# A change to a kernel

A Trainium2 kernel in raw Bass for eight cores. Each change is traced through the code before it is run; then its result is given, and at the end why.

## The inputs

From the reference program:

~~~python
kernel_name = 'mk_prb_d1_jaxref_1024_ab427d'
def setup_inputs(seed: int = 0):
    np.random.seed(seed)
    _w = jnp.asarray
    def _L0_attn_setup():
        import jax, jax.numpy as jnp
        import numpy as np
        import math
        D_MODEL = 1024
        EMB = 1024
        key = jax.random.key(seed)
        ks = jax.random.split(key, 9)
        s = 1.0 / math.sqrt(EMB)
        x = jax.random.normal(ks[0], (4, 2048, EMB), dtype=jnp.float32)
        W1 = jax.random.uniform(ks[1], (EMB, EMB), minval=-s, maxval=s)
        b1 = jax.random.uniform(ks[2], (EMB,), minval=-s, maxval=s)
        W2 = jax.random.uniform(ks[3], (EMB, EMB), minval=-s, maxval=s)
        b2 = jax.random.uniform(ks[4], (EMB,), minval=-s, maxval=s)
        W3 = jax.random.uniform(ks[5], (EMB, EMB), minval=-s, maxval=s)
        b3 = jax.random.uniform(ks[6], (EMB,), minval=-s, maxval=s)
        W4 = jax.random.uniform(ks[7], (EMB, EMB), minval=-s, maxval=s)
        b4 = jax.random.uniform(ks[8], (EMB,), minval=-s, maxval=s)
        return {'x': x, 'W1': W1, 'b1': b1, 'W2': W2, 'b2': b2, 'W3': W3, 'b3': b3, 'W4': W4, 'b4': b4}
    _L0_attn_in = _L0_attn_setup()
    def _L0_ffn_setup():
        import jax, jax.numpy as jnp
        import numpy as np
        OUT_FEATURES = 512
        IN_FEATURES = 512
        def _unfold_tt(G1, G2):
            W = jnp.einsum('abcd,cefg->abefdg', G1, G2)
            return W.reshape(OUT_FEATURES, IN_FEATURES)
        key = jax.random.key(seed)
        ks = jax.random.split(key, 5)
        std = np.sqrt(2.0 / IN_FEATURES).astype(np.float32)
        x = jax.random.normal(ks[0], (8, 4096, 2 * IN_FEATURES), dtype=jnp.float32)
        G1_R = jax.random.uniform(ks[1], (1, 32, 4, 32), jnp.float32, -std, std)
        G2_R = jax.random.uniform(ks[2], (4, 16, 1, 16), jnp.float32, -std, std)
        G1_I = jax.random.uniform(ks[3], (1, 32, 4, 32), jnp.float32, -std, std)
        G2_I = jax.random.uniform(ks[4], (4, 16, 1, 16), jnp.float32, -std, std)
        bias_real = jnp.zeros((OUT_FEATURES,), jnp.float32)
        bias_imag = jnp.zeros((OUT_FEATURES,), jnp.float32)
        return {'x': x, 'G1_R': G1_R, 'G2_R': G2_R, 'G1_I': G1_I, 'G2_I': G2_I, 'bias_real': bias_real, 'bias_imag': bias_imag}
    _L0_ffn_in = _L0_ffn_setup()
    _d = {
        "L0_attn_x": _L0_attn_in["x"],
        "L0_attn_W1": _L0_attn_in["W1"],
        "L0_attn_b1": _L0_attn_in["b1"],
        "L0_attn_W2": _L0_attn_in["W2"],
        "L0_attn_b2": _L0_attn_in["b2"],
        "L0_attn_W3": _L0_attn_in["W3"],
        "L0_attn_b3": _L0_attn_in["b3"],
        "L0_attn_W4": _L0_attn_in["W4"],
        "L0_attn_b4": _L0_attn_in["b4"],
        "L0_ffn_G1_R": _L0_ffn_in["G1_R"],
        "L0_ffn_G2_R": _L0_ffn_in["G2_R"],
        "L0_ffn_G1_I": _L0_ffn_in["G1_I"],
        "L0_ffn_G2_I": _L0_ffn_in["G2_I"],
        "L0_ffn_bias_real": _L0_ffn_in["bias_real"],
        "L0_ffn_bias_imag": _L0_ffn_in["bias_imag"],
    }
    _x0 = _d["L0_attn_x"]
    _d["L0_attn_x"] = jax.random.normal(jax.random.fold_in(jax.random.key(seed), 1), (8, 4096, 1024), dtype=_x0.dtype)
    del _x0
    return _d
~~~

## The kernel

This version passes the check below. Parts that the changes do not touch are left out, as marked.

~~~python
import numpy as np
import concourse.bass as bass
import concourse.mybir as mybir
from concourse.bass_utils import run_bass_kernel_spmd
from contextlib import ExitStack
F32 = mybir.dt.float32
BF16 = mybir.dt.bfloat16
AF = mybir.ActivationFunctionType
ALU = mybir.AluOpType
AX = mybir.AxisListType
D = 1024
NCORES = 8
SCALE = 0.03125
T = 4096
NT = T // 128
NTB = T // 512
NGRP = NT // 4
NP = NT // 2
NF1 = 28
AFOLD = 13
NPE = 8
def build_nc():
    nc = bass.Bass("TRN2", target_bir_lowering=False,
                   dynamic_dma_scratch_size=4096)
    x_d = nc.dram_tensor("x", [T, D], F32, kind="ExternalInput").ap()
    w1_d = nc.dram_tensor("W1", [D, D], F32, kind="ExternalInput").ap()
    b1_d = nc.dram_tensor("b1", [D], F32, kind="ExternalInput").ap()
    w2_d = nc.dram_tensor("W2", [D, D], F32, kind="ExternalInput").ap()
    b2_d = nc.dram_tensor("b2", [D], F32, kind="ExternalInput").ap()
    w3_d = nc.dram_tensor("W3", [D, D], F32, kind="ExternalInput").ap()
    b3_d = nc.dram_tensor("b3", [D], F32, kind="ExternalInput").ap()
    w4_d = nc.dram_tensor("W4", [D, D], F32, kind="ExternalInput").ap()
    b4_d = nc.dram_tensor("b4", [D], F32, kind="ExternalInput").ap()
    g1r_d = nc.dram_tensor("G1R", [1, 32, 4, 32], F32, kind="ExternalInput").ap()
    g2r_d = nc.dram_tensor("G2R", [4, 16, 1, 16], F32, kind="ExternalInput").ap()
    g1i_d = nc.dram_tensor("G1I", [1, 32, 4, 32], F32, kind="ExternalInput").ap()
    g2i_d = nc.dram_tensor("G2I", [4, 16, 1, 16], F32, kind="ExternalInput").ap()
    br_d = nc.dram_tensor("brl", [512], F32, kind="ExternalInput").ap()
    bi_d = nc.dram_tensor("bim", [512], F32, kind="ExternalInput").ap()
    out_d = nc.dram_tensor("out", [T, D], F32, kind="ExternalOutput").ap()
    y_d = nc.dram_tensor("y_scratch", [T, D], F32, kind="Internal").ap()
    q_d = nc.dram_tensor("q_scratch", [NGRP, 128, 4096], BF16, kind="Internal").ap()
    es = ExitStack()
    E = es.enter_context
    XT = E(nc.sbuf_tensor("XT", [128, 8, T], BF16))
    V = E(nc.sbuf_tensor("V", [128, NT, D], BF16))
    T1 = E(nc.sbuf_tensor("T1", [128, 16, 512], BF16))
    T2 = E(nc.sbuf_tensor("T2", [128, 16, 512], BF16))
    T4 = E(nc.sbuf_tensor("T4", [128, 16, 512], BF16))
    PT = E(nc.sbuf_tensor("PT", [128, 5, 16, 128], BF16))
    Et = E(nc.sbuf_tensor("Et", [128, 4096], BF16))
    gq = E(nc.sbuf_tensor("gq", [128, 2, 8, 128], BF16))
    y = E(nc.sbuf_tensor("y", [128, 2, D], F32))
    XS = E(nc.sbuf_tensor("XS", [128, 4, 128], BF16))
    XS2 = E(nc.sbuf_tensor("XS2", [128, 4, 128], BF16))
    b1c = E(nc.sbuf_tensor("b1c", [128, 8], BF16))
    cc = E(nc.sbuf_tensor("cc", [128, 9], F32))
    su = E(nc.sbuf_tensor("su", [128, 1], F32))
    rstd = E(nc.sbuf_tensor("rstd", [128, NT], F32))
    nmr = E(nc.sbuf_tensor("nmr", [128, NT], F32))
    c2 = E(nc.sbuf_tensor("c2", [128, NT], F32))
    rraw = E(nc.sbuf_tensor("rraw", [128, NT], F32))
    rrow = E(nc.sbuf_tensor("rrow", [128, NT], F32))
    mx8 = E(nc.sbuf_tensor("mx8", [128, 8], F32))
    mxv = E(nc.sbuf_tensor("mxv", [128, 1], F32))
    mxr = E(nc.sbuf_tensor("mxr", [128, 1], F32))
    ngm = E(nc.sbuf_tensor("ngm", [128, 2], F32))
    r4 = E(nc.sbuf_tensor("r4", [128, 2, 4], F32))
    fx = E(nc.sbuf_tensor("fx", [128, 1], F32))
    r2 = E(nc.sbuf_tensor("r2", [128, 2], F32))
    rsm = E(nc.sbuf_tensor("rsm", [128, 1], F32))
    rrv = E(nc.sbuf_tensor("rrv", [128, 2], F32))
    A = T4[:, :, :].rearrange("p k n -> p (k n)").rearrange("p (a n) -> p a n", a=8)
    W34 = T2[:, :, :].rearrange("p k n -> p (k n)").rearrange("p (a n) -> p a n", a=8)
    Wf = (PT[:, 2:5, :, :].rearrange("p s a n -> p (s a n)")
          .rearrange("p (q n) -> p q n", q=4))
    GT = (PT[:, 0:2, :, :].rearrange("p s a n -> p (s a n)")
          .rearrange("p (t c n) -> p t c n", t=4, c=8))
    gtflat = GT.rearrange("p t c n -> p (t c n)")
    GT7 = (T1[:, 0:8, :].rearrange("p k n -> p (k n)")
           .rearrange("p (t c n) -> p t c n", t=4, c=8))
    t1f = T1[:, :, :].rearrange("p k n -> p (k n)").bitcast(F32)
    cb = t1f[:, 2048:3072]
    ub = t1f[:, 3072:4096]
    xg = [t1f[:, 0:1024], t1f[:, 1024:2048], y[:, 0, :], Et[:, 2048:4096].bitcast(F32)]
    ylast = XT[:, 0, :].bitcast(F32).rearrange("p (h n) -> p h n", h=2)
    stage4 = [y[:, 0, :], y[:, 1, :], t1f[:, 0:1024], t1f[:, 1024:2048]]
    xsum = [XS, XS2]
    b4_in = y[:, 1, :]
# ... lines 90 to 123 left out
    ring = E(nc.psum_tensor("ring", [128, 2048], F32))
    po = E(nc.psum_tensor("po", [128, 1024], F32))
    pf = E(nc.psum_tensor("pf", [128, 1024], F32))
    bank = [ring[:, 512 * b:512 * (b + 1)] for b in range(4)]
    pt = [bank[b].bitcast(BF16).rearrange("p (j n) -> p j n", j=8) for b in range(2)]
    big = [po, pf]
    obank = [po[:, 0:512], po[:, 512:1024], pf[:, 0:512], pf[:, 512:1024]]
# ... lines 131 to 139 left out
    def sem(name):
        return E(nc.semaphore(name))
# ... lines 142 to 151 left out
    s_rraw, s_rrow = sem("rraw"), sem("rrow")
    s_add1, s_add2, s_add3 = sem("add1"), sem("add2"), sem("add3")
# ... lines 154 to 160 left out
    s_ln, s_rstd, s_w34e = sem("ln"), sem("rstd"), sem("w34e")
    s_vev, s_ae, s_gev, s_exp, s_f = sem("vev"), sem("ae"), sem("gev"), sem("exp"), sem("f")
    s_id, s_lnap, s_wsum, s_cba = sem("id"), sem("lnap"), sem("wsum"), sem("cba")
    s_xs, s_t1, s_t4 = sem("xs"), sem("t1"), sem("t4")
# ... lines 165 to 167 left out
    d_w2 = [sem(f"d_w2{k}") for k in range(4)]
    d_w1 = [sem(f"d_w1{k}") for k in range(4)]
    d_w4a = [sem(f"d_w4a{k}") for k in range(4)]
    d_w4b = sem("d_w4b")
    d_w3 = [sem(f"d_w3{k}") for k in range(8)]
    d_xg = [sem(f"d_xg{k}") for k in range(4)]
    d_xt = [sem("d_xt0"), sem("d_xt1")]
    d_xs = [sem(f"d_xs{k}") for k in range(4)]
    d_ys = [sem(f"d_ys{k}") for k in range(4)]
    d_qs = sem("d_qs")
    d_q = [sem("d_q0"), sem("d_q1")]
    d_p = [sem(f"d_p{k}") for k in range(4)]
    d_y = [sem("d_y0"), sem("d_y1")]
    d_out = [sem("d_out0"), sem("d_out1")]
    def step_groups(k):
        w2 = [("w2", k - 1)] if 1 <= k < 9 else []
        return ([("xn", k + 2)] if k + 2 < NPE else []) + w2
    groups = ([("w3", m) for m in range(8)] + [("xn", 0), ("xn", 1)]
              + [g for k in range(NT) for g in step_groups(k)])
    seq = {g: q for q, g in enumerate(groups)}
    def turned(k):
        if k < NPE:
            q = seq["xn", k]
            return s_pt[q % 2], q // 2 + 1
        return d_xt[k % 2], 16 * ((k - NPE) // 2 + 1)
    def rows(k):
        return slice(k * 128, (k + 1) * 128)
    def sb(i):
        return i % 4 if i < NF1 else i % 2
    def fills(i):
        return i // 4 + 1 if i < NF1 else NF1 // 4 + (i - NF1) // 2 + 1
    def stage(i):
        return stage4[sb(i)]
    def sync_program(e):
        for ri, g1 in enumerate((g1r_d, g1i_d)):
            e.dma_start(g1n[ri], bass.AP(g1.tensor, 0, [[32, 128], [1, 32]])
                        ).then_inc(d_g1[ri], 16)
        e.wait_ge(d_w4b, 16)
        for k in range(4):
            e.dma_start(xg[k], x_d[rows(k), :]).then_inc(d_xg[k], 16)
        for k in range(NT):
            e.wait_ge(s_lnap, k + 1)
            if k >= NPE:
                if k == 24:
                    e.wait_ge(s_am, 16)
                e.dma_start_transpose(XT[:, :, rows(k)], xnn[k % 2]).then_inc(d_xt[k % 2], 16)
            if k + 4 < NT:
                e.dma_start(xg[k % 4], x_d[rows(k + 4), :]).then_inc(d_xg[k % 4], 16)
            if k in (11, 13, 15, 17):
                p = (k - 11) // 2
# ... lines 218 to 226 left out
            elif k == 27:
# ... lines 228 to 230 left out
                e.dma_start(bias_in[:, 512:1024], bass.AP(bi_d.tensor, 0, [[0, 128], [1, 512]])
                            ).then_inc(d_bb, 16)
        def load_x(i):
            e.dma_start(stage(i), x_d[rows(i), :]).then_inc(d_xs[sb(i)], 16)
        def store_y(i):
            e.wait_ge(s_add3, i + 1)
            e.dma_start(y_d[rows(i), :], stage(i)).then_inc(d_ys[sb(i)], 16)
        def stored(i):
            e.wait_ge(d_ys[sb(i)], 16 * fills(i))
        def load_q(t):
            e.dma_start(gq[:, t % 2, :, :].rearrange("p c n -> p (c n)"),
                        q_d[t // 4][:, 1024 * (t % 4):1024 * (t % 4 + 1)]
                        ).then_inc(d_q[t % 2], 16)
        def load_y(t):
            dst = y if t < NT - 2 else ylast
            e.dma_start(dst[:, t % 2, :], y_d[rows(t), :]).then_inc(d_y[t % 2], 16)
        def turn_p(t, h):
            p, q = divmod(t, 2)
            e.wait_ge(s_nrm, 2 * t + h + 1)
            if p == 0:
                if q == 0:
                    e.wait_ge(d_qs, 16 * (NGRP - 1))
                else:
                    e.wait_ge(s_k3, NT)
            else:
                e.wait_ge(s_vp, 7 * (p - 1) + (3, 4, 5, 7)[2 * q + h])
            e.dma_start_transpose(PT[:, 2 * q + h, :, :], Et[:, 2048 * h:2048 * (h + 1)]
                                  ).then_inc(d_p[2 * q + h], 16)
        e.wait_ge(s_lnap, NT)
        load_x(0)
        load_x(2)
        load_x(3)
        e.wait_ge(s_cbe, 2)
        load_x(1)
        e.wait_ge(d_qs, 16)
        load_q(0)
        load_q(1)
        for i in range(NF1):
            store_y(i)
            if i >= 1 and i + 3 < NF1 + 2:
                stored(i - 1)
                load_x(i + 3)
        def store_out(t):
            src = y if t < NT - 2 else ylast
            e.dma_start(out_d[rows(t), :], src[:, t % 2, :]).then_inc(d_out[t % 2], 16)
        for p in range(NP):
            m = p - 1
            if m >= 1:
                e.wait_ge(d_out[0], 16 * m)
            if m >= 0:
                if m == 0:
                    stored(NT - 2)
                load_y(2 * m)
                if m >= 1:
                    e.wait_ge(s_yh, m)
                    store_out(2 * m - 1)
                    e.wait_ge(d_out[1], 16 * m)
                else:
                    stored(NT - 1)
                load_y(2 * m + 1)
            if p == 0:
                store_y(NF1)
                stored(NF1)
                load_x(NF1 + 2)
            e.wait_ge(s_smm, NTB * (2 * p) + NTB)
            if p + 1 < NP:
                load_q(2 * p + 2)
            if p == 0:
                store_y(NF1 + 1)
            turn_p(2 * p, 0)
            turn_p(2 * p, 1)
            if p == 0:
                stored(NF1 + 1)
                load_x(NF1 + 3)
                store_y(NF1 + 2)
            e.wait_ge(s_smm, NTB * (2 * p + 1) + NTB)
            if p + 1 < NP:
                load_q(2 * p + 3)
            else:
                load_y(NT - 2)
                load_y(NT - 1)
            if p == 0:
                store_y(NF1 + 3)
            if p == NP - 1:
                turn_p(2 * p + 1, 0)
                turn_p(2 * p + 1, 1)
            if m >= 0:
                e.wait_ge(s_yf, m + 1)
                store_out(2 * m)
            if p < NP - 1:
                turn_p(2 * p + 1, 0)
                turn_p(2 * p + 1, 1)
# ... lines 323 to 326 left out
        o = NT - 1
        e.dma_start(out_d[rows(o), 512:1024], ylast[:, 1, 512:1024]).then_inc(d_out[1], 16)
        e.wait_ge(s_yh, NP)
        e.dma_start(out_d[rows(o), 0:512], ylast[:, 1, 0:512]).then_inc(d_out[1], 16)
        e.wait_ge(d_out[0], 16 * NP)
        e.wait_ge(d_out[1], 16 * (NP + 1))
    def gpsimd_program(e):
        def load_pair(dst, src, k, done):
            e.dma_start(dst[:, 2 * k:2 * k + 2, :],
                        src[256 * k:256 * (k + 1), :]
                        .rearrange("(c p) n -> p c n", p=128)).then_inc(done, 16)
        def load_row(m):
            e.dma_start(W3raw[:, m, :], w3_d[rows(m), :]).then_inc(d_w3[m], 16)
        load_row(0)
        e.memset(ident[:, :], 0.0).then_inc(s_id, 1)
# ... lines 342 to 356 left out
        def ln_apply(k):
            e.wait_ge(s_nmr, k + 1)
            if k >= NPE + 2:
                e.wait_ge(d_xt[k % 2], 16 * ((k - NPE) // 2))
            elif k >= 2:
                e.wait_ge(s_xtp, k - 1)
            e.tensor_scalar(xnn[k % 2], xg[k % 4], rstd[:, k:k + 1], nmr[:, k:k + 1],
                            ALU.mult, ALU.add).then_inc(s_lnap, 1)
# ... lines 365 to 379 left out
        def x_sum(i):
            if i == 0:
                e.wait_ge(s_vmm, NT)
            elif i >= 2:
                e.wait_ge(s_k1, i - 1)
            e.tensor_tensor(xsum[i % 2][:, :, :], XT[:, 0:4, rows(i)], XT[:, 4:8, rows(i)],
                            ALU.add).then_inc(s_xs, 1)
        e.wait_ge(s_cbe, 2)
        x_sum(0)
        for i in range(NT):
            if i + 1 < NT:
                x_sum(i + 1)
            e.wait_ge(s_rraw, i + 1)
            e.tensor_tensor(stage(i), stage(i), cb, ALU.add).then_inc(s_cba, 1)
    def vector_program(e):
        def stats(k):
            s = k % 4
            e.wait_ge(d_xg[k % 4], 16 * (k // 4 + 1))
            e.bn_stats(bn6[:, s, 0:6], xg[k % 4][:, 0:512]).then_inc(s_bns, 1)
            e.bn_stats(bn6[:, s, 6:12], xg[k % 4][:, 512:1024]).then_inc(s_bns, 1)
            e.wait_ge(s_bns, 2 * k + 2)
            e.bn_aggr(bn2[:, s, :], bn6[:, s, :]).then_inc(s_bna, 1)
            e.wait_ge(s_bna, k + 1)
            e.tensor_scalar_add(vep[:, s, :], bn2[:, s, 1:2], 1e-5).then_inc(s_vep, 1)
        def shift(k):
            e.wait_ge(s_rstd, k + 1)
            e.tensor_scalar(nmr[:, k:k + 1], bn2[:, k % 4, 0:1], rstd[:, k:k + 1], -1.0,
                            ALU.mult, ALU.mult).then_inc(s_nmr, 1)
        def evict_group(g):
            kind, n = g
            if seq[g] % 2:
                return
            e.wait_ge({"w3": s_w3tp, "xn": s_xtp, "w2": s_w2tp}[kind], n + 1)
            dst = {"w3": W3T, "xn": XT, "w2": W2T}[kind]
            e.tensor_copy(dst[:, :, rows(n)], pt[0]).then_inc(s_pt[0], 1)
        def step(k):
            if k + 3 < NT:
                shift(k + 3)
            for g in step_groups(k):
                evict_group(g)
            if k + 4 < NT:
                stats(k + 4)
# ... lines 422 to 470 left out
        for k in range(NT):
            step(k)
            if k == 10:
                e.wait_ge(s_cm, 1)
                e.tensor_copy(cc[:, :], bank[2][:, 0:9]).then_inc(s_c, 1)
            if 10 <= k < 17:
                weight_op(2 * k - 13)
# ... lines 478 to 480 left out
            if k == AFOLD + 8:
                for h in range(2):
                    e.wait_ge(s_ubm, 2)
                    e.tensor_copy(ub[:, 512 * h:512 * (h + 1)], bank[2 + h]).then_inc(s_ub, 1)
                e.wait_ge(s_ub, 2)
                e.reduce_sum(su[:, :], ub[:, :], axis=AX.X).then_inc(s_su, 1)
# ... lines 487 to 496 left out
        e.tensor_scalar(c2[:, :], nmr[:, :], su[:, 0:1], cc[:, 8:9],
                        ALU.mult, ALU.add).then_inc(s_c2, 1)
        def row_const(i):
            e.wait_ge(d_xs[sb(i)], 16 * fills(i))
            if i == 0:
                e.wait_ge(s_vev, NT)
                e.wait_ge(s_c2, 1)
            e.scalar_tensor_tensor(junk, stage(i), 1.0, ub, ALU.mult, ALU.mult,
                                   accum_out=rraw[:, i:i + 1]).then_inc(s_rraw, 1)
            e.wait_ge(s_rraw, i + 1)
            e.tensor_scalar(rrow[:, i:i + 1], rraw[:, i:i + 1], rstd[:, i:i + 1],
                            c2[:, i:i + 1], ALU.mult, ALU.add).then_inc(s_rrow, 1)
        def layer_adds(i):
            st = stage(i)
            e.wait_ge(s_cba, i + 1)
            e.wait_ge(s_k2, i + 1)
            e.tensor_add(st[:, 512:1024], st[:, 512:1024], obank[0]).then_inc(s_add2, 1)
            e.wait_ge(s_k1, i + 1)
            e.wait_ge(s_add2, i + 1)
            both = st.rearrange("p (h n) -> p h n", h=2)
            e.tensor_add(both, both, obank[1].unsqueeze(1).broadcast_to([128, 2, 512])
                         ).then_inc(s_add1, 1)
            e.wait_ge(s_k3, i + 1)
            e.wait_ge(s_add1, i + 1)
            e.tensor_sub(st[:, 0:512], st[:, 0:512], obank[2]).then_inc(s_add3, 1)
        def t3_part(c):
            ks = slice(4 * c, 4 * c + 4)
            e.tensor_sub(b12[:, ks, :], b22[:, ks, :], b12[:, ks, :]).then_inc(s_t3, 1)
        def t2_part(c):
            ks = slice(4 * c, 4 * c + 4)
            e.wait_ge(s_t3, c + 1)
            e.tensor_add(T2[:, ks, :], b12[:, ks, :], b11[:, ks, :]).then_inc(s_t2, 1)
        def t4_part(c):
            ks = slice(4 * c, 4 * c + 4)
            if c == 0:
                e.wait_ge(s_t2, 4)
            e.tensor_sub(T4[:, ks, :], b21[:, ks, :], T2[:, ks, :]).then_inc(s_t4, 1)
        def t1_part(c):
            ks = slice(4 * c, 4 * c + 4)
            if c == 0:
                e.wait_ge(s_t2, 4)
                e.wait_ge(s_cba, NT)
                e.wait_ge(s_rraw, NT)
                e.wait_ge(d_qs, 16 * NGRP)
            e.tensor_sub(T1[:, ks, :], b22[:, ks, :], T2[:, ks, :]).then_inc(s_t1, 1)
        row_const(0)
        for i in range(NF1):
            if i + 1 < NF1:
                row_const(i + 1)
            layer_adds(i)
        def block_max(t, b):
            e.wait_ge(s_smm, NTB * t + b + 1)
            e.reduce_max(mx8[:, b:b + 1], bank[b % 4], axis=AX.X).then_inc(s_smx, 1)
        def running_max(t, h):
            n = 2 * t + h
            e.wait_ge(s_smx, NTB * t + 4 * h + 4)
            e.reduce_max(mxv[:, :], mx8[:, 0:4 * h + 4], axis=AX.X).then_inc(s_mxv, 1)
            e.wait_ge(s_mxv, n + 1)
            e.wait_ge(s_rrow, t + 1)
            e.tensor_scalar_add(mxr[:, :], mxv[:, :], rrow[:, t:t + 1]).then_inc(s_mxr, 1)
            e.wait_ge(s_mxr, n + 1)
            if t >= 1 and h == 0:
                e.wait_ge(s_f, t)
            e.tensor_scalar(ngm[:, h:h + 1], mxr[:, :], rrow[:, t:t + 1], -SCALE,
                            ALU.subtract, ALU.mult).then_inc(s_ngm, 1)
        def normalize(t):
# ... lines 563 to 566 left out
            e.wait_ge(s_r2, t + 1)
            e.wait_ge(s_f, t + 1)
            e.tensor_scalar(rsm[:, :], r2[:, 0:1], fx[:, 0:1], r2[:, 1:2],
                            ALU.mult, ALU.add).then_inc(s_rs, 1)
            e.wait_ge(s_rs, t + 1)
            e.reciprocal(rrv[:, 1:2], rsm[:, :]).then_inc(s_rr, 1)
            e.wait_ge(s_rr, t + 1)
            e.tensor_scalar_mul(rrv[:, 0:1], rrv[:, 1:2], fx[:, 0:1]).then_inc(s_fr, 1)
            e.wait_ge(s_fr, t + 1)
            for h in range(2):
# ... lines 577 to 579 left out
        def sums_13(m):
            e.wait_ge(d_p[2], 16 * (m + 1))
            e.wait_ge(d_p[3], 16 * (m + 1))
            if m >= 1:
                e.wait_ge(s_vp, 7 * (m - 1) + 6)
            e.tensor_add(slot[4], slot[2], slot[3]).then_inc(s_s1, 1)
            e.wait_ge(d_p[0], 16 * (m + 1))
            e.tensor_sub(slot[2], slot[0], slot[2]).then_inc(s_s3, 1)
        def sum_2(m):
            e.wait_ge(s_s1, m + 1)
            e.wait_ge(s_vp, 7 * m + 1)
            e.tensor_sub(slot[0], slot[4], slot[0]).then_inc(s_s2, 1)
        def sum_4(m):
            e.wait_ge(s_s2, m + 1)
            e.wait_ge(d_p[1], 16 * (m + 1))
            e.wait_ge(s_vp, 7 * m + 2)
            e.tensor_sub(slot[1], slot[1], slot[0]).then_inc(s_s4, 1)
        def yq(m, r, c):
            return (y if m < NP - 1 else ylast)[:, r, 512 * c:512 * (c + 1)]
        def add_p1(m):
            e.wait_ge(d_y[0], 16 * (m + 1))
            e.wait_ge(s_vp, 7 * m + 1)
            e.tensor_add(yq(m, 0, 0), yq(m, 0, 0), R).then_inc(s_ya, 1)
        def add_p2(m):
            e.wait_ge(s_vp, 7 * m + 2)
            e.wait_ge(s_ya, m + 1)
            e.tensor_add(yq(m, 0, 0), yq(m, 0, 0), W0).then_inc(s_yb, 1)
        def add_p6(m):
            e.wait_ge(d_y[1], 16 * (m + 1))
            e.wait_ge(s_vp, 7 * m + 3)
            e.tensor_add(yq(m, 1, 0), yq(m, 1, 0), R).then_inc(s_yc, 1)
        def add_p3(m):
            e.wait_ge(s_vp, 7 * m + 4)
            e.tensor_add(yq(m, 0, 1), yq(m, 0, 1), W1).then_inc(s_yd, 1)
        def add_p7(m):
            e.wait_ge(s_vp, 7 * m + 5)
            e.tensor_add(yq(m, 1, 1), yq(m, 1, 1), W2).then_inc(s_ye, 1)
        def add_p5(m):
            e.wait_ge(s_vp, 7 * m + 6)
            e.wait_ge(s_yd, m + 1)
            e.wait_ge(s_ye, m + 1)
            right = (y if m < NP - 1 else ylast)[:, :, 512:1024]
            e.tensor_add(right, right, R.unsqueeze(1).broadcast_to([128, 2, 512])
                         ).then_inc(s_yf, 1)
        def add_p4(m):
            e.wait_ge(s_vp, 7 * m + 7)
            e.wait_ge(s_yc, m + 1)
            e.tensor_add(yq(m, 1, 0), yq(m, 1, 0), W2).then_inc(s_yh, 1)
        for p in range(NP):
            m = p - 1
            for s in range(4):
                t, h = 2 * p + s // 2, s % 2
                block_max(t, 4 * h)
                if p == 0:
                    t3_part(s)
                elif s == 0:
                    if m >= 1:
                        add_p4(m - 1)
                elif s == 2:
                    add_p6(m)
                elif s == 3 and p < NP - 1:
                    add_p7(m)
                block_max(t, 4 * h + 1)
                block_max(t, 4 * h + 2)
                if p == 0:
                    row_const(NF1 + s)
                block_max(t, 4 * h + 3)
                running_max(t, h)
                if p == 0:
                    layer_adds(NF1 + s)
                    t2_part(s)
                elif s == 0:
                    sums_13(m)
                    add_p1(m)
                    sum_2(m)
                elif s == 1:
                    sum_4(m)
                    add_p2(m)
                elif s == 2:
                    add_p3(m)
                elif p == NP - 1:
                    add_p7(m)
                if p == 1:
                    for c in (2 * (s % 2), 2 * (s % 2) + 1):
                        t1_part(c) if s < 2 else t4_part(c)
                if h == 1:
                    normalize(t)
# ... lines 667 to 680 left out
    def scalar_program(e):
        def ln_rstd(k):
            e.wait_ge(s_vep, k + 1)
            e.activation(sd1[:, k % 4, :], vep[:, k % 4, :], AF.Ln).then_inc(s_ln, 1)
            e.wait_ge(s_ln, k + 1)
            e.activation(rstd[:, k:k + 1], sd1[:, k % 4, :], AF.Exp,
                         scale=-0.5).then_inc(s_rstd, 1)
        def evict_group(g):
            kind, n = g
            if seq[g] % 2 == 0:
                return
            e.wait_ge({"w3": s_w3tp, "xn": s_xtp, "w2": s_w2tp}[kind], n + 1)
            dst = {"w3": W3T, "xn": XT, "w2": W2T}[kind]
            e.activation(dst[:, :, rows(n)], pt[1], AF.Identity).then_inc(s_pt[1], 1)
        def evict_v(k):
            e.wait_ge(s_vmm, k + 1)
            e.activation(V[:, k, :], big[(k + 1) % 2][:, :], AF.Identity).then_inc(s_vev, 1)
        def step(k):
            if k >= 1:
                evict_v(k - 1)
            for g in step_groups(k):
                evict_group(g)
            if AFOLD <= k < AFOLD + 8:
                for n in (2 * (k - AFOLD), 2 * (k - AFOLD) + 1):
                    e.wait_ge(s_am, n + 1)
                    e.activation(A[:, k - AFOLD, 512 * (n % 2):512 * (n % 2 + 1)],
                                 bank[2 + n % 2], AF.Identity).then_inc(s_ae, 1)
            if k + 4 < NT:
                ln_rstd(k + 4)
        def evict_chunk(n):
            g, c = divmod(n, 8)
            src = bank[c % 4] if g < NGRP - 1 else obank[3]
            dst = GT if g < NGRP - 1 else GT7
            e.wait_ge(s_gmm, n + 1)
            if n == 0:
                e.wait_ge(s_wdv, 28)
                e.wait_ge(s_c, 1)
            elif n == 8 * (NGRP - 1):
                for k in (NF1 - 2, NF1 - 1):
                    e.wait_ge(d_ys[sb(k)], 16 * fills(k))
            elif c == 0:
                e.wait_ge(d_qs, 16 * g)
            e.activation(dst[:, :, c, :], src.rearrange("p (t n) -> p t n", t=4),
                         AF.Identity, bias=cc[:, c:c + 1]).then_inc(s_gev, 1)
            if c == 7:
                e.wait_ge(s_gev, n + 1)
                e.dma_start(q_d[g], dst.rearrange("p t c n -> p (t c n)")).then_inc(d_qs, 16)
        def evict_w34(n0, n1):
            for n in range(n0, n1):
                m, h = fold[n]
                hs = slice(512 * h, 512 * (h + 1))
                e.wait_ge(s_w34m, n + 1)
                e.activation(W34[:, m, hs] if m < 8 else cb[:, hs], obank[n % 4],
                             AF.Identity).then_inc(s_w34e, 1)
        for ri, g2 in enumerate((g2r_d, g2i_d)):
            e.dma_start(g2n[ri], bass.AP(g2.tensor, 0, [[16, 64], [1, 16]])).then_inc(d_g2, 16)
# ... lines 737 to 761 left out
        evict_w34(17, 18)
        evict_group(("xn", 1))
        for k in range(NT - 1):
            step(k)
            if k == NT - 2:
                for n in range(8):
                    evict_chunk(n)
        evict_v(NT - 2)
        evict_v(NT - 1)
        for n in range(8, 8 * (NGRP - 1)):
            evict_chunk(n)
        for t in range(NT):
            for h in range(2):
                n = 2 * t + h
                if n < 4:
                    evict_chunk(8 * (NGRP - 1) + 2 * n)
                e.wait_ge(s_ngm, n + 1)
                if t == 0 and h == 0:
                    e.wait_ge(d_xt[0], 16 * ((NT - NPE) // 2))
                    e.wait_ge(d_xt[1], 16 * ((NT - NPE) // 2))
                elif t >= 1:
                    e.wait_ge(d_p[2 * ((t - 1) % 2) + h], 16 * ((t - 1) // 2 + 1))
                for v in range(2):
                    a = 2048 * h + 1024 * v
                    e.activation(Et[:, a:a + 1024], ring[:, 1024 * v:1024 * (v + 1)], AF.Exp,
                                 bias=ngm[:, h:h + 1], scale=SCALE,
                                 accum_out=r4[:, t % 2, 2 * h + v:2 * h + v + 1]
                                 ).then_inc(s_exp, 1)
                if n < 4:
                    evict_chunk(8 * (NGRP - 1) + 2 * n + 1)
            e.activation(fx[:, :], ngm[:, 0:1], AF.Exp, bias=ngm[:, 1:2], scale=-1.0
                         ).then_inc(s_f, 1)
    def tensor_program(e):
        def turn(g):
            kind, n = g
            q = seq[g]
            if kind == "xn":
                e.wait_ge(s_lnap, n + 1)
                src, done = xnn[n % 2], s_xtp
            else:
                d_w, raw, done = {"w3": (d_w3[n], W3raw, s_w3tp),
                                  "w2": (d_w2[n // 2], W2raw, s_w2tp)}[kind]
                e.wait_ge(d_w, 16)
                src = raw[:, n, :]
            if q >= 2:
                e.wait_ge(s_pt[q % 2], q // 2)
            for j in range(8):
                tp = e.transpose(pt[q % 2][:, j, :], src[:, rows(j)], ident[:, :])
            tp.then_inc(done, 1)
        def v_half(k, h):
            if h == 0:
                e.wait_ge(*turned(k))
                if k == 0:
                    e.wait_ge(s_w34e, 18)
                else:
                    e.wait_ge(s_vev, k - 1)
            for j in range(8):
                mm = e.matmul(big[(k + 1) % 2][:, h * 512:(h + 1) * 512],
                              XT[:, j, rows(k)], W34[:, j, h * 512:(h + 1) * 512],
                              start=(j == 0), stop=(j == 7))
            if h == 1:
                mm.then_inc(s_vmm, 1)
        def g_chunk(n):
            g, c = divmod(n, 8)
            if n == 0:
                e.wait_ge(s_ae, 16)
                for k in (0, 1):
                    e.wait_ge(s_pt[k], (len(groups) - 1 - k) // 2 + 1)
                e.wait_ge(s_ub, 2)
            elif g == NGRP - 1:
                e.wait_ge(s_gev, n)
            elif n >= 4:
                e.wait_ge(s_gev, n - 3)
            for k in range(8):
                mm = e.matmul(bank[c % 4] if g < NGRP - 1 else obank[3], A[:, k, rows(c)],
                              XT[:, k, g * 512:(g + 1) * 512],
                              start=(k == 0), stop=(k == 7))
            mm.then_inc(s_gmm, 1)
        e.wait_ge(s_idf, 1)
        turn(("w3", 0))
        turn(("w3", 1))
        for ri in range(2):
            e.wait_ge(s_g1e, ri + 1)
            for q in range(4):
                mm = e.matmul(gps[ri][:, rows(q)],
                              g1e[ri][:, q].rearrange("p d g -> p (d g)"), identF,
                              start=True, stop=True)
            mm.then_inc(s_gtp, 1)
        turn(("w3", 2))
        turn(("w3", 3))
# ... lines 852 to 855 left out
        for ri in range(2):
            mm = e.matmul(g2ps[ri], g2e[ri].rearrange("p d g -> p (d g)"), identF[0:64, 0:64],
                          start=True, stop=True)
        mm.then_inc(s_gtp, 1)
        for p in range(4):
            e.wait_ge(d_w4a[p], 16)
            for m in range(4):
# ... lines 863 to 867 left out
                if p == 3:
                    mm.then_inc(s_w34m, 1)
        def fold34(n0, n1):
            for n in range(n0, n1):
# ... lines 872 to 879 left out
                for j in range(8):
                    mm = e.matmul(obank[n % 4],
                                  W3T[:, j, rows(m)] if m < 8 else b3rep[:, j, :],
                                  W4half[h][:, j, :], start=(j == 0), stop=(j == 7))
                mm.then_inc(s_w34m, 1)
        turn(("w3", 4))
        fold34(4, 5)
# ... lines 887 to 896 left out
        def small_c():
            for b in range(2):
                e.wait_ge(s_pt[b], (len(groups) - 1 - b) // 2 + 1)
            for m in range(8):
                for j in range(8):
                    e.matmul(bank[2][:, m:m + 1], W2T[:, j, rows(m)], b1c[:, j:j + 1],
                             start=(j == 0), stop=(j == 7))
            for j in range(8):
                mm = e.matmul(bank[2][:, 8:9], b2rep[:, j, :], b1c[:, j:j + 1],
                              start=(j == 0), stop=(j == 7))
            mm.then_inc(s_cm, 1)
        def a_block(m):
            e.wait_ge(d_w1t[m // 2], 32)
            for h in range(2):
                if m >= 1:
                    e.wait_ge(s_ae, 2 * m + h - 1)
                elif h == 0:
                    e.wait_ge(s_c, 1)
                for j in range(8):
                    mm = e.matmul(bank[2 + h], W1T[:, j, rows(m)],
                                  W2T[:, j, h * 512:(h + 1) * 512],
                                  start=(j == 0), stop=(j == 7))
                mm.then_inc(s_am, 1)
        def u_row():
            for h in range(2):
                e.wait_ge(s_ae, 15 + h)
                for j in range(8):
                    mm = e.matmul(bank[2 + h], b2rep[:, j, :],
                                  W1T[:, j, h * 512:(h + 1) * 512],
                                  start=(j == 0), stop=(j == 7))
                mm.then_inc(s_ubm, 1)
        def layer(i):
            if i == 0:
                e.wait_ge(s_wsum, 2)
                e.wait_ge(s_vev, NT)
            else:
                e.wait_ge(s_add2, i)
            for c in range(4):
                mm = e.matmul(obank[0], XT[:, c, rows(i)], Wf[:, c, 512:1024],
                              start=(c == 0), stop=(c == 3))
            mm.then_inc(s_k2, 1)
            e.wait_ge(s_xs, i + 1)
            if i >= 1:
                e.wait_ge(s_add1, i)
            for c in range(4):
                mm = e.matmul(obank[1], xsum[i % 2][:, c, :], Wf[:, c, 0:512],
                              start=(c == 0), stop=(c == 3))
            mm.then_inc(s_k1, 1)
            if i >= 1:
                e.wait_ge(s_add3, i)
            for c in range(4):
                mm = e.matmul(obank[2], XT[:, 4 + c, rows(i)], Wf[:, c, 1024:1536],
                              start=(c == 0), stop=(c == 3))
            mm.then_inc(s_k3, 1)
        for k in range(NT - 1):
            for g in step_groups(k):
# ... lines 953 to 955 left out
            if k == NT - 2:
                for n in range(8):
                    g_chunk(n)
            v_half(k, 0)
            v_half(k, 1)
            if k == 9:
                small_c()
            elif k == AFOLD + 7:
                u_row()
        v_half(NT - 1, 0)
        v_half(NT - 1, 1)
        done = 0
        for n in range(8, 8 * (NGRP - 1)):
            g_chunk(n)
            while (n - 7) * NF1 >= (done + 1) * 8 * (NGRP - 2):
                layer(done)
                done += 1
        def scores(t, h):
            if h == 0:
                e.wait_ge(d_q[t % 2], 16 * (t // 2 + 1))
            n = 2 * t + h
            for b in range(4):
                if b % 2 == 0:
                    if n >= 1:
                        e.wait_ge(s_exp, 2 * (n - 1) + b // 2 + 1)
                    elif b == 0:
                        e.wait_ge(s_gev, 8 * (NGRP - 1))
                tb = 4 * h + b
                for c in range(8):
                    mm = e.matmul(bank[b], gq[:, t % 2, c, :],
                                  XT[:, c, tb * 512:(tb + 1) * 512],
                                  start=(c == 0), stop=(c == 7))
                mm.then_inc(s_smm, 1)
        def values(m, n0, n1):
            for n in range(n0, n1):
                k, j = divmod(n, 16)
                if j == 0:
                    if k == 0:
                        e.wait_ge(d_p[0], 16 * (m + 1))
                        if m == 0:
                            e.wait_ge(s_rraw, NT)
                            e.wait_ge(s_add3, NT)
                        else:
                            e.wait_ge(s_yf, m)
                    elif k == 1:
                        e.wait_ge(d_p[1], 16 * (m + 1))
                        if m >= 1:
                            e.wait_ge(s_yb, m)
                    elif k == 2:
                        if m == 0:
                            e.wait_ge(s_t2, 4)
                        e.wait_ge(s_s2, m + 1)
                        e.wait_ge(s_ya, m + 1)
                    elif k == 3:
                        e.wait_ge(s_s4, m + 1)
                        if m >= 1:
                            e.wait_ge(s_yd, m)
                    elif k == 4:
                        e.wait_ge(s_s3, m + 1)
                        if m >= 1:
                            e.wait_ge(s_yh, m)
                    elif k == 5:
                        if m == 0:
                            e.wait_ge(s_t1, 4)
                        e.wait_ge(s_s1, m + 1)
                        e.wait_ge(s_yc, m + 1)
                    else:
                        if m == 0:
                            e.wait_ge(s_t4, 4)
                        e.wait_ge(d_p[3], 16 * (m + 1))
                        e.wait_ge(s_ye, m + 1)
                ps = (R, W0, R, W1, W2, R, W2)[k]
                left = PT[:, (0, 1, 0, 1, 2, 4, 3)[k], j, :]
                right = (b11, b21, T2, b22, b12, T1, T4)[k][:, j, :]
                mm = e.matmul(ps, left, right, start=(j == 0 and k in (0, 1, 3, 4)),
                              stop=(j == 15), skip_group_check=(k in (2, 5, 6)))
                if j == 15:
                    mm.then_inc(s_vp, 1)
        for p in range(NP):
            for s in range(4):
                scores(2 * p + s // 2, s % 2)
                if p == 0:
                    g_chunk(8 * (NGRP - 1) + 2 * s)
                    layer(NF1 + s)
                    g_chunk(8 * (NGRP - 1) + 2 * s + 1)
                elif p < NP - 1:
                    values(p - 1, 28 * s, 28 * s + 28)
                else:
                    values(p - 1, (0, 28, 52, 70)[s], (28, 52, 70, 112)[s])
        values(NP - 1, 0, 112)
    with nc.Block() as block:
        block.sync(sync_program)
        block.gpsimd(gpsimd_program)
        block.vector(vector_program)
# ... lines 1050 to 1052 left out
    nc.finalize()
    return nc
def kernel(L0_attn_x, L0_attn_W1, L0_attn_b1, L0_attn_W2, L0_attn_b2,
           L0_attn_W3, L0_attn_b3, L0_attn_W4, L0_attn_b4,
# ... lines 1057 to 1076 left out
~~~

## The check

Each version is built for the chip and then run in the instruction-level simulator with its race detector on. The run must end, and the outputs must be finite and agree with the reference within bounds. A version can fail by a data race, a semaphore race, a deadlock, NaN or inf, wrong values, a read of memory that it has not written, or a refusal by the build. The simulator fills memory that was never written with NaN and refuses most reads of bytes that still belong to an earlier tile.

## Change 1, to the kernel above

~~~diff
--- before.py
+++ after.py
@@ -16,7 +16,7 @@
 NTB = T // 512
 NGRP = NT // 4
 NP = NT // 2
-NF1 = 28
+NGE = NGRP - 2
 AFOLD = 13
 NPE = 8
 def build_nc():
@@ -77,7 +77,7 @@
     GT = (PT[:, 0:2, :, :].rearrange("p s a n -> p (s a n)")
           .rearrange("p (t c n) -> p t c n", t=4, c=8))
     gtflat = GT.rearrange("p t c n -> p (t c n)")
-    GT7 = (T1[:, 0:8, :].rearrange("p k n -> p (k n)")
+    GTL = (T1[:, 0:8, :].rearrange("p k n -> p (k n)")
            .rearrange("p (t c n) -> p t c n", t=4, c=8))
     t1f = T1[:, :, :].rearrange("p k n -> p (k n)").bitcast(F32)
     cb = t1f[:, 2048:3072]
@@ -174,7 +174,7 @@
     d_xt = [sem("d_xt0"), sem("d_xt1")]
     d_xs = [sem(f"d_xs{k}") for k in range(4)]
     d_ys = [sem(f"d_ys{k}") for k in range(4)]
-    d_qs = sem("d_qs")
+    d_qs, d_ql = sem("d_qs"), sem("d_ql")
     d_q = [sem("d_q0"), sem("d_q1")]
     d_p = [sem(f"d_p{k}") for k in range(4)]
     d_y = [sem("d_y0"), sem("d_y1")]
@@ -193,9 +193,9 @@
     def rows(k):
         return slice(k * 128, (k + 1) * 128)
     def sb(i):
-        return i % 4 if i < NF1 else i % 2
+        return i % 4
     def fills(i):
-        return i // 4 + 1 if i < NF1 else NF1 // 4 + (i - NF1) // 2 + 1
+        return i // 4 + 1
     def stage(i):
         return stage4[sb(i)]
     def sync_program(e):
@@ -249,7 +249,7 @@
             e.wait_ge(s_nrm, 2 * t + h + 1)
             if p == 0:
                 if q == 0:
-                    e.wait_ge(d_qs, 16 * (NGRP - 1))
+                    e.wait_ge(d_qs, 16 * NGE)
                 else:
                     e.wait_ge(s_k3, NT)
             else:
@@ -265,9 +265,9 @@
         e.wait_ge(d_qs, 16)
         load_q(0)
         load_q(1)
-        for i in range(NF1):
+        for i in range(NT):
             store_y(i)
-            if i >= 1 and i + 3 < NF1 + 2:
+            if i >= 1 and i + 3 < NT:
                 stored(i - 1)
                 load_x(i + 3)
         def store_out(t):
@@ -279,38 +279,26 @@
                 e.wait_ge(d_out[0], 16 * m)
             if m >= 0:
                 if m == 0:
-                    stored(NT - 2)
+                    stored(NT - 4)
                 load_y(2 * m)
                 if m >= 1:
                     e.wait_ge(s_yh, m)
                     store_out(2 * m - 1)
                     e.wait_ge(d_out[1], 16 * m)
                 else:
-                    stored(NT - 1)
+                    stored(NT - 3)
                 load_y(2 * m + 1)
-            if p == 0:
-                store_y(NF1)
-                stored(NF1)
-                load_x(NF1 + 2)
             e.wait_ge(s_smm, NTB * (2 * p) + NTB)
             if p + 1 < NP:
                 load_q(2 * p + 2)
-            if p == 0:
-                store_y(NF1 + 1)
             turn_p(2 * p, 0)
             turn_p(2 * p, 1)
-            if p == 0:
-                stored(NF1 + 1)
-                load_x(NF1 + 3)
-                store_y(NF1 + 2)
             e.wait_ge(s_smm, NTB * (2 * p + 1) + NTB)
             if p + 1 < NP:
                 load_q(2 * p + 3)
             else:
                 load_y(NT - 2)
                 load_y(NT - 1)
-            if p == 0:
-                store_y(NF1 + 3)
             if p == NP - 1:
                 turn_p(2 * p + 1, 0)
                 turn_p(2 * p + 1, 1)
@@ -537,11 +525,11 @@
                 e.wait_ge(s_t2, 4)
                 e.wait_ge(s_cba, NT)
                 e.wait_ge(s_rraw, NT)
-                e.wait_ge(d_qs, 16 * NGRP)
+                e.wait_ge(d_ql, 16 * (NGRP - NGE))
             e.tensor_sub(T1[:, ks, :], b22[:, ks, :], T2[:, ks, :]).then_inc(s_t1, 1)
         row_const(0)
-        for i in range(NF1):
-            if i + 1 < NF1:
+        for i in range(NT):
+            if i + 1 < NT:
                 row_const(i + 1)
             layer_adds(i)
         def block_max(t, b):
@@ -641,12 +629,9 @@
                     add_p7(m)
                 block_max(t, 4 * h + 1)
                 block_max(t, 4 * h + 2)
-                if p == 0:
-                    row_const(NF1 + s)
                 block_max(t, 4 * h + 3)
                 running_max(t, h)
                 if p == 0:
-                    layer_adds(NF1 + s)
                     t2_part(s)
                 elif s == 0:
                     sums_13(m)
@@ -709,22 +694,25 @@
                 ln_rstd(k + 4)
         def evict_chunk(n):
             g, c = divmod(n, 8)
-            src = bank[c % 4] if g < NGRP - 1 else obank[3]
-            dst = GT if g < NGRP - 1 else GT7
+            src = bank[c % 4] if g < NGE else obank[c % 4]
+            dst = GT if g < NGE else GTL
             e.wait_ge(s_gmm, n + 1)
             if n == 0:
                 e.wait_ge(s_wdv, 28)
                 e.wait_ge(s_c, 1)
-            elif n == 8 * (NGRP - 1):
-                for k in (NF1 - 2, NF1 - 1):
+            elif n == 8 * NGE:
+                for k in (NT - 2, NT - 1):
                     e.wait_ge(d_ys[sb(k)], 16 * fills(k))
+            elif c == 0 and g < NGE:
+                e.wait_ge(d_qs, 16 * g)
             elif c == 0:
-                e.wait_ge(d_qs, 16 * g)
+                e.wait_ge(d_ql, 16 * (g - NGE))
             e.activation(dst[:, :, c, :], src.rearrange("p (t n) -> p t n", t=4),
                          AF.Identity, bias=cc[:, c:c + 1]).then_inc(s_gev, 1)
             if c == 7:
                 e.wait_ge(s_gev, n + 1)
-                e.dma_start(q_d[g], dst.rearrange("p t c n -> p (t c n)")).then_inc(d_qs, 16)
+                e.dma_start(q_d[g], dst.rearrange("p t c n -> p (t c n)")
+                            ).then_inc(d_qs if g < NGE else d_ql, 16)
         def evict_w34(n0, n1):
             for n in range(n0, n1):
                 m, h = fold[n]
@@ -768,13 +756,11 @@
                     evict_chunk(n)
         evict_v(NT - 2)
         evict_v(NT - 1)
-        for n in range(8, 8 * (NGRP - 1)):
+        for n in range(8, 8 * NGE):
             evict_chunk(n)
         for t in range(NT):
             for h in range(2):
                 n = 2 * t + h
-                if n < 4:
-                    evict_chunk(8 * (NGRP - 1) + 2 * n)
                 e.wait_ge(s_ngm, n + 1)
                 if t == 0 and h == 0:
                     e.wait_ge(d_xt[0], 16 * ((NT - NPE) // 2))
@@ -787,10 +773,12 @@
                                  bias=ngm[:, h:h + 1], scale=SCALE,
                                  accum_out=r4[:, t % 2, 2 * h + v:2 * h + v + 1]
                                  ).then_inc(s_exp, 1)
+                if h == 1:
+                    e.activation(fx[:, :], ngm[:, 0:1], AF.Exp, bias=ngm[:, 1:2], scale=-1.0
+                                 ).then_inc(s_f, 1)
                 if n < 4:
-                    evict_chunk(8 * (NGRP - 1) + 2 * n + 1)
-            e.activation(fx[:, :], ngm[:, 0:1], AF.Exp, bias=ngm[:, 1:2], scale=-1.0
-                         ).then_inc(s_f, 1)
+                    for c in range(4):
+                        evict_chunk(8 * NGE + 4 * n + c)
     def tensor_program(e):
         def turn(g):
             kind, n = g
@@ -828,12 +816,14 @@
                 for k in (0, 1):
                     e.wait_ge(s_pt[k], (len(groups) - 1 - k) // 2 + 1)
                 e.wait_ge(s_ub, 2)
-            elif g == NGRP - 1:
-                e.wait_ge(s_gev, n)
-            elif n >= 4:
+            elif n == 8 * NGE:
+                e.wait_ge(s_add2, NT)
+                e.wait_ge(s_add1, NT)
+                e.wait_ge(s_add3, NT)
+            elif n >= 4 and not 8 * NGE < n < 8 * NGE + 4:
                 e.wait_ge(s_gev, n - 3)
             for k in range(8):
-                mm = e.matmul(bank[c % 4] if g < NGRP - 1 else obank[3], A[:, k, rows(c)],
+                mm = e.matmul((bank if g < NGE else obank)[c % 4], A[:, k, rows(c)],
                               XT[:, k, g * 512:(g + 1) * 512],
                               start=(k == 0), stop=(k == 7))
             mm.then_inc(s_gmm, 1)
@@ -965,9 +955,9 @@
         v_half(NT - 1, 0)
         v_half(NT - 1, 1)
         done = 0
-        for n in range(8, 8 * (NGRP - 1)):
+        for n in range(8, 8 * NGE):
             g_chunk(n)
-            while (n - 7) * NF1 >= (done + 1) * 8 * (NGRP - 2):
+            while (n - 7) * NT >= (done + 1) * 8 * (NGE - 1):
                 layer(done)
                 done += 1
         def scores(t, h):
@@ -979,7 +969,7 @@
                     if n >= 1:
                         e.wait_ge(s_exp, 2 * (n - 1) + b // 2 + 1)
                     elif b == 0:
-                        e.wait_ge(s_gev, 8 * (NGRP - 1))
+                        e.wait_ge(s_gev, 8 * NGE)
                 tb = 4 * h + b
                 for c in range(8):
                     mm = e.matmul(bank[b], gq[:, t % 2, c, :],
@@ -993,8 +983,7 @@
                     if k == 0:
                         e.wait_ge(d_p[0], 16 * (m + 1))
                         if m == 0:
-                            e.wait_ge(s_rraw, NT)
-                            e.wait_ge(s_add3, NT)
+                            e.wait_ge(s_gev, 8 * NGRP)
                         else:
                             e.wait_ge(s_yf, m)
                     elif k == 1:
@@ -1035,9 +1024,8 @@
             for s in range(4):
                 scores(2 * p + s // 2, s % 2)
                 if p == 0:
-                    g_chunk(8 * (NGRP - 1) + 2 * s)
-                    layer(NF1 + s)
-                    g_chunk(8 * (NGRP - 1) + 2 * s + 1)
+                    for c in range(4):
+                        g_chunk(8 * NGE + 4 * s + c)
                 elif p < NP - 1:
                     values(p - 1, 28 * s, 28 * s + 28)
                 else:
~~~

### Trace

1. Hunks in order.
- `NF1 = 28` goes and `NGE = NGRP - 2` = 6 comes.
- `GT7` becomes `GTL`, over the same bytes, T1[:, 0:8].
- A new semaphore `d_ql` appears beside `d_qs`.
- `sb` and `fills` become plain `i % 4` and `i // 4 + 1`.
- `turn_p` waits `d_qs` at 96, not 112.
- The sync store loop covers all 32 tiles. Its p == 0 extras go, and `stored(NT - 4)`, `stored(NT - 3)` guard `load_y(0)`, `load_y(1)`.
- `t1_part` waits `d_ql` at 32.
- The vector loop runs 32 layers, and the p == 0 `row_const`/`layer_adds` go.
- `evict_chunk`: groups 6 and 7 go through obank[0..3] and GTL and count on `d_ql`.
- ACT runs early chunks to 47, moves `fx` ahead of the late evictions, and evicts four chunks per score half.
- `g_chunk` gets new waits and banks. The PE layer pacing changes, the first `scores` waits `s_gev` 48, `values` waits `s_gev` 64, and four late chunks follow each score half.

2. Pacing of layers. The condition is `(n - 7) * 32 >= (done + 1) * 40`.
- n=8: 32 < 40, no layer. n=9: 64 gives layer 0. n=47: 1280 >= 40·32, so `done` ends at 32.
- All 32 layers are issued before `scores`, which agrees with `for i in range(NT)` on the vector engine and in `x_sum`.

3. Sync staging, slots i % 4.
- Preloads are 0, 2, 3, 1. At i=1 the program stores tile 1, waits `stored(0)` (d_ys[0] >= 16) and loads tile 4 into slot 0. At i=14 it waits `stored(13)` and loads 17 into slot 1. At i=28 it waits `stored(27)` and loads 31 into slot 3. At i=29..31 it only stores.
- Each slot gets 8 loads and 8 stores, so d_ys ends at 128, and `fills(28..31)` = 8.
- Each reuse follows the previous store's full count, so no two increments of one d_ys are in flight together.

4. Can this loop block? `store_y(i)` waits `s_add3`, which needs vector `layer_adds(i)`. That waits cba, k2, k1 and k3.
- On the vector engine `row_const(i + 1)` precedes `layer_adds(i)`. It needs load i+1, which was issued at sync iteration i-2, after `stored(i - 3)`, so it needs only earlier adds.
- GpSimd `x_sum(i + 1)` waits `s_k1` >= i, that is, layer i-1. PE layer i+1 waits the adds of layer i.
- The early chunks wait on ACT, which from chunk 8 on waits only `s_gmm` and its own `s_gev` and `d_qs`. There is no cycle.

5. Do late chunks collide with layers in obank? Layers write obank[0..2]. `g_chunk(48)` waits `s_add2`, `s_add1` and `s_add3` at NT, so every vector read is done.
- Chunks 49 to 51 follow in queue order behind those waits. Chunk 49 writes obank[1], read by add1; chunk 50 writes obank[2], read by add3; chunk 51 writes obank[3], whose V evictions ended before `layer(0)` (`s_vev` NT).
- Chunk 52 reuses obank[0] and waits `s_gev` 49, so eviction 48 is done. Chunk 63 waits 60, so eviction 59 from the same bank is done. ACT reading one bank while PE writes another is allowed, because collisions are per bank and quadrant, as the Trainium skill's PSUM page states.

6. The ring banks. Early chunks reach n=47 in `bank[c % 4]`; `scores(0, 0)` waits `s_gev` 48. Later halves wait `s_exp` as before, and late chunks no longer touch the ring. Clean.

7. ACT against PE order.
- ACT runs exps 0, evict 48–51, exps 1, fx, evict 52–55, exps 2, evict 56–59, exps 3, fx, evict 60–63. PE runs scores 0, chunks 48–51, scores 1, chunks 52–55, and so on.
- `scores` n=1 waits `s_exp` 1, given by exps 0, ahead of eviction 48. Eviction 48 needs chunk 48, issued ahead of scores 1. Chunk 52 needs eviction 48 only, and nothing behind scores 2.
- Eviction 56 waits `d_ql` 16, from the DMA that ACT itself issued after 55.
- At t=1 ACT waits d_p[0], d_p[1]. Sync turns those after `s_nrm`, and `normalize(0)` needs `s_f` 1, now given before evictions 52–55. Vector `running_max(1, 0)` also waits `s_f` 1. No cycle appears; part of `normalize` is left out.

8. Is fx safe when moved? It sits at h == 1 after `e.wait_ge(s_ngm, n + 1)` with n = 2t+1, so both ngm columns are written. `ngm` column 0 is not rewritten until `s_f` t is seen. Closed by that wait.

9. GTL against stage slots 2 and 3, the same bytes (t1f 0:2048). Eviction 48 waits d_ys[2] and d_ys[3] at 128, so tiles 30 and 31 have left. Sync issues those stores inside its loop before `s_smm` is awaited, so ACT cannot starve. Group 7 rewrites GTL only after `d_ql` 16.

10. GT and PT slots 0–1. `turn_p(0, h)` waits `d_qs` 96. All six early stores count there, each awaited by the next group's c == 0, so the count is exact. Slots 2 and 3 wait `s_k3` NT, so Wf is read out.

11. T1 and T4 overwrites. `t1_part(0)` at p=1 waits `d_ql` 32, cba 32 and rraw 32, hence GTL, cb and ub are free. T4 aliases A, which late chunks read. `t4_part` follows in vector order, after `d_ql` 32, and that implies `s_gmm` 64. All of these arrive without help from vector p=1: eviction 63 needs `s_ngm` 4, issued at p=0.

12. Which reads lost a wait? `load_q(24)` reads q_d[6], now counted on `d_ql`, which sync never waits.
- Vector waits `d_ql` 32, then raises `s_t1`. PE waits `s_t1` 4 in `values(0, …)` at k == 5, during p=1. Sync at p=11 waits an `s_smm` from later matmuls. The order is carried through. `load_q(4)` to `load_q(23)` follow the `d_qs` 96 wait in p=0.
- `load_y(30)` and `load_y(31)` need tiles 30 and 31 in DRAM: ACT's d_ys waits precede `s_gev` 49 to 64, and `values(0)` waits 64, again ahead of the awaited `s_smm`. `load_y(0)` and `load_y(1)` overwrite y slots 0 and 1 after tiles 28 and 29 are stored.

13. `values` at m == 0 lost `s_rraw` NT and `s_add3` NT. `s_gev` 64 implies chunk 48, which awaited `s_add3` 32. Vector reaches that only after `row_const(31)`'s own `s_rraw` wait. Both are implied. The definitions of `junk`, R and W0–W2 are left out; the moved `row_const` calls now all finish before the first `block_max`, so they are earlier than before against anything late.

14. Remaining names: `NF1` and `GT7` have no printed use left. No SBUF or PSUM tensor is added. The evictions read PSUM on ACT, which is legal.

15. No step ends in a failure. The riskiest new access is chunks 48–50 writing banks that vector adds read, closed by `e.wait_ge(s_add3, NT)` and its two neighbours. Second is q_d[6] read without a direct wait, closed through `s_t1`. The forecast is that the version passes.

Verdict before the run: it passes the check (chance of passing: 90 in 100).

### Result

The version passed the check. It also gave the right result on a Trainium2 chip.

## Why change 1 passed

A near version failed with a semaphore race:

~~~text
SemaphoreRace: Activation (I-10683) increments semaphore 219:d_qs from 96 to 112 and is not ordered after SP (I-287)'s wait for it >= 96, which can be met by Activation (I-10654) (incremented it to 96) and also by this update: on hardware the wait may pass after either.
~~~

From that version to this one:

~~~diff
--- before.py
+++ after.py
@@ -175,5 +175,5 @@
     d_xs = [sem(f"d_xs{k}") for k in range(4)]
     d_ys = [sem(f"d_ys{k}") for k in range(4)]
-    d_qs = sem("d_qs")
+    d_qs, d_ql = sem("d_qs"), sem("d_ql")
     d_q = [sem("d_q0"), sem("d_q1")]
     d_p = [sem(f"d_p{k}") for k in range(4)]
@@ -526,5 +526,5 @@
                 e.wait_ge(s_cba, NT)
                 e.wait_ge(s_rraw, NT)
-                e.wait_ge(d_qs, 16 * NGRP)
+                e.wait_ge(d_ql, 16 * (NGRP - NGE))
             e.tensor_sub(T1[:, ks, :], b22[:, ks, :], T2[:, ks, :]).then_inc(s_t1, 1)
         row_const(0)
@@ -704,11 +704,14 @@
                 for k in (NT - 2, NT - 1):
                     e.wait_ge(d_ys[sb(k)], 16 * fills(k))
+            elif c == 0 and g < NGE:
+                e.wait_ge(d_qs, 16 * g)
             elif c == 0:
-                e.wait_ge(d_qs, 16 * g)
+                e.wait_ge(d_ql, 16 * (g - NGE))
             e.activation(dst[:, :, c, :], src.rearrange("p (t n) -> p t n", t=4),
                          AF.Identity, bias=cc[:, c:c + 1]).then_inc(s_gev, 1)
             if c == 7:
                 e.wait_ge(s_gev, n + 1)
-                e.dma_start(q_d[g], dst.rearrange("p t c n -> p (t c n)")).then_inc(d_qs, 16)
+                e.dma_start(q_d[g], dst.rearrange("p t c n -> p (t c n)")
+                            ).then_inc(d_qs if g < NGE else d_ql, 16)
         def evict_w34(n0, n1):
             for n in range(n0, n1):
~~~

The easiest place to break was the count on the stores to `q_d`. Sync's first `turn_p` overwrites GT's bytes in PT, so it waits `e.wait_ge(d_qs, 16 * NGE)`, that is 96, for the six early stores. Groups 6 and 7 are now evicted and stored during the scores of p == 0, about when that wait stands. Nothing orders group 6's store after sync's wait or after the completion of group 5's store: ACT issues it after eviction 55, before its first `d_p` wait, and eviction 48 waits for `d_ys`, not for `d_qs` at 96. Group 7's store follows the exps of t=1, which wait for `d_p[0]` and `d_p[1]`, so it does come after sync's wait.

The near version put all eight stores on `d_qs`. Its message says so: the Activation increment from 96 to 112 is not ordered after SP's wait for >= 96, which either update can meet. The rule: an increment that a wait did not count but that can also meet it must be ordered after the wait or after the increments that the wait counted. The DMA page gives the chip's reason: stores in flight that share a semaphore can fill a count with their partial engine increments.

Here `.then_inc(d_qs if g < NGE else d_ql, 16)` ends `d_qs` at 96 exactly, and the two late stores make 32 on `d_ql`, which `t1_part` awaits as `16 * (NGRP - NGE)`. In the kernel before the change only group 7 came late: the wait was for 112 and the count could reach 128. There eviction 63 and the store of group 7 followed the exps of t=1, h=1. ACT's waits for `d_p[0]` and `d_p[1]` stand ahead of them, and the transposes that raise those counts are issued after sync's wait, so that store was ordered after it.

The trace in hindsight. The forecast was right. Step 10 decided it: `d_qs` ends at 96 and each early store is awaited by the next group, except the last, which sync's 96 and no later group on `d_qs` covers. That is a slip in step 10: "each awaited by the next group's c == 0" holds for groups 0 to 4 only; group 5's store is awaited by `turn_p`, since group 6 enters at `n == 8 * NGE` and waits `d_ys`. Step 10 did not say what a shared semaphore would have done. The pass settles step 7's doubt about a cycle, which rested partly on the left-out part of `normalize`, and step 13's on the left-out `junk`, R and W0–W2. Recounted and sound: 32 layers by n=47, d_ys 128, `s_gev` 48 and 64, `d_ql` 32.

To carry over. When a change moves some DMA stores past a wait that counts earlier stores on the same semaphore, check whether a late store's increment can meet that wait; if nothing orders it after the wait or after the increments that the wait counts, add one of these orders or give the late stores their own semaphore.
